# Gated graph message passing over sorted edges, then row normalization

A Trainium2 kernel in Tile, and a series of changes to it. Each change is traced through the code, then its result is given.

Edges are processed in steps of `P` partitions by `K` slots: `PLAIN` = 26 early steps in `early_part`, then `part` for the steps up to `NS`, which also serve some source rows below `HR * HOT` from on-chip tables. GpSimd gathers rows for a later step into a ring of `NZ` = 6 `zbuf` tiles, the Vector and Scalar engines compute the logits and weights, and the Tensor engine adds the weighted rows per node into `bank_a`. Two steps form a block; the sums of each step are copied into the block's tile `"a"`, and a shift matrix carries them into the next step before `own` and `normalize` finish the block. `place`, a generator advanced a little in each step, sorts a set's edges into hot and ordinary ones. Tile orders accesses as the code traces them, and failed checks gathered in `bad` send the whole computation to `any_dst`.

## The kernel

This version passes the check below. Parts that the changes do not touch are left out, as marked.

~~~python
from contextlib import ExitStack, contextmanager
import concourse.bass as bass
import concourse.tile as tile
from concourse import mybir
from concourse.bass import IndirectOffsetOnAxis, ds
from concourse.masks import make_identity
from concourse._compat import with_exitstack
F32 = mybir.dt.float32
BF16 = mybir.dt.bfloat16
F16 = mybir.dt.float16
I32 = mybir.dt.int32
U16 = mybir.dt.uint16
AF = mybir.ActivationFunctionType
OP = mybir.AluOpType
AX = mybir.AxisListType
SP = mybir.EngineType.SP
IN_ORDER = {mybir.EngineType.PE, mybir.EngineType.DVE, mybir.EngineType.Activation}
P = 128
D = 128
K = 8
J = K // 2
KV = 4
BE = K * P
SUB = 2
SW = 56
HALF = 64
AW = 130
ZW = 2 * AW
G = 4
TC = 8
TG = 7
NZ = 6
NW = 4
AHEAD = 4
LEAD = 3
LB = 5
NH = 8
NX = NH // 2
FIRST = P // K
MORE = 10
PLAIN = FIRST + MORE
HS = 16
HR = 40
HT = 2
HB = 8
HX = HB + SUB
RG = 4
HK = HR * HS
HQ = HK // P
HOT = P * HT
LEADS = (0, 1, 2, 2, 3, 4, 5, 6, 6, 7)
NU = 4
BP = J * P
RW = BP + HK
NO = 3
NY = 3
W0 = 4
LISTS = 2
S2 = P // LISTS
CE = 1656
HL = CE // LISTS
WL = HL + 1
BL = BE // LISTS
BPL = BL // 2
HE = HS // LISTS
HKL = HR * HE
BIG = 1 << 14
AREA = 1 << 14
TOP = (1 << 23) + 63 * AREA
MOVES = 9
TAKEN = -float(1 << 26)
NOT = P
EPS = 1e-5
@with_exitstack
# ... lines 75 to 87 left out
):
    nc = tc.nc
    N = x.shape[0]
    E = src.shape[0]
    E1 = PLAIN * BE
    NS = PLAIN - (E1 - E) // CE
    NF = PLAIN + (E - E1) // CE
    TAIL = E - E1 - (NF - PLAIN) * CE
    NK = NS // SUB
    JT = -(-TAIL // (2 * P))
    assert HOT == 256 and SW < AREA // HOT == 64 and -(-N // HOT) < 63 and CE % LISTS == 0 and N * HOT < 1 << 24
    assert N < BIG and HR * HOT <= N and len(LEADS) == HR // RG
    assert HK % P == 0 and HX % SUB == 0 and PLAIN % SUB == 0 and SW < HALF and SUB * HALF == P
    assert NS == NF + 1 and NS % SUB == 0 and TAIL <= BL and SUB == 2
    chunks = [(n0, P, TC) for n0 in range(0, N - P * TC + 1, P * TC)]
    n0 = len(chunks) * P * TC
    while n0 < N:
        t = max(1, (N - n0) // P)
        p_ = min(P, (N - n0) // t)
        chunks.append((n0, p_, t))
        n0 += p_ * t
    const = ctx.enter_context(tc.tile_pool(name="const", bufs=1))
    dram = ctx.enter_context(tc.tile_pool(name="dram", bufs=1, space=bass.MemoryType.DRAM))
    z = dram.tile([N, 2 * D], F32, name="z")
    u_d = dram.tile([N, D], F32, name="u_d")
    ep = ctx.enter_context(tc.tile_pool(name="edges", bufs=1))
    pp = ctx.enter_context(tc.tile_pool(name="placed", bufs=2))
    sets = [(s0, min(S2, NS - s0), min(S2, NF - s0)) for s0 in range(PLAIN, NS, S2)]
    placed = {0: (const.tile([P, K, PLAIN], I32, name="src0"),
                  const.tile([P, K, PLAIN], BF16, name="rel0"), None)}
    def set_of(s):
        s0 = 0 if s < PLAIN else PLAIN + (s - PLAIN) // S2 * S2
        return placed[s0], s - s0
# ... lines 121 to 125 left out
    def load(i):
        s0, n, full = sets[i]
        es = ep.tile([P, WL], I32, name="es")
        ed = ep.tile([P, WL], I32, name="ed")
        dp = ep.tile([P, 1], I32, name="dp")
# ... lines 131 to 148 left out
    of_buf = const.tile([P, HT * RG * HB * HS], F32, name="of")
    tabs = const.tile([P, HR, HT, D], F32, name="tabs")
# ... lines 151 to 169 left out
    wts = const.tile([P, 2, D], F32, name="wts")
# ... lines 171 to 175 left out
    wni = const.tile([P, 2, D], F32, name="wni")
# ... lines 177 to 180 left out
    for name, v in (("w2_r", W2), ("b4_r", b4)):
        rows[name] = const.tile([P, D], F32, name=name)
# ... lines 183 to 185 left out
    b2_c = const.tile([P, 1], F32, name="b2_c")
# ... lines 187 to 190 left out
    ident_b = const.tile([P, P], BF16, name="ident_b")
    iota_row = const.tile([P, P], F32, name="iota_row")
    nc.gpsimd.iota(iota_row, pattern=[[1, P]], base=0, channel_multiplier=0,
                   allow_small_or_imprecise_dtypes=True)
    iota_p = const.tile([P, 1], F32, name="iota_p")
    nc.gpsimd.iota(iota_p, pattern=[[0, 1]], base=0, channel_multiplier=1,
                   allow_small_or_imprecise_dtypes=True)
    lag = const.tile([P, HALF], F32, name="lag")
    nc.gpsimd.iota(lag, pattern=[[-1, HALF]], base=0, channel_multiplier=1,
                   allow_small_or_imprecise_dtypes=True)
    terms = [early(D, BF16) for _ in range(3)]
    rest = early(D)
    b4_t, third = (early(n, BF16)[:HALF + 1] for n in (D, P))
    nc.vector.memset(b4_t, 0.0)
    nc.vector.memset(third, 0.0)
    nc.vector.tensor_copy(terms[0], b4_r)
    nc.vector.tensor_sub(rest, b4_r, terms[0])
    nc.vector.tensor_copy(terms[1], rest)
    nc.vector.tensor_sub(terms[2], rest, terms[1])
    for i, t in enumerate(terms):
        at = slice(i * HALF // 2, i * HALF // 2 + 1)
        nc.vector.tensor_copy(b4_t[at], t[at])
        nc.vector.memset(third[at], 1.0)
    eps_c = const.tile([P, 1], F32, name="eps_c")
    nc.vector.memset(eps_c, EPS)
    ones_r = const.tile([1, P], F32, name="ones_r")
    nc.vector.memset(ones_r, 1.0)
    cps = ctx.enter_context(tc.tile_pool(name="ps_c", bufs=1, space=bass.MemoryType.PSUM))
    fix = cps.tile([P, 512], F32, name="fix")
    iota_f = fix[:, :HALF].rearrange("p (o m) -> p o m", o=1)
    w2_b = fix[:, HALF:HALF + D]
    scratch_d = fix[:, 2 * P:]
    assert HALF + D <= 2 * P - 2 * K and HQ == G + 1
    own_f = const.tile([P, D], F32, name="own_f")
    gate = fix[:, 2 * P - 2 * K:2 * P].rearrange("p (i k) -> p i k", k=K)
    w2_f = w2_r.rearrange("p (o m) -> p o m", o=1)
    oh_all = const.tile([P, NO * RW], F32, name="oh")
    assert NO * BE <= NO * RW
    at_first = const.tile([P, PLAIN // SUB], F32, name="at_first")
    y2_buf = [const.tile([P, D], F32, name=f"y2{i}") for i in range(2 * NY)]
# ... lines 231 to 234 left out
    away = const.tile([P, 1], F32, name="away")
    mine = const.tile([P, 1], F32, name="mine")
    def constants():
# ... lines 238 to 241 left out
        half = const.tile([P, 1], F32, name="half")
# ... lines 243 to 249 left out
        nodes = const.tile([P, HT], F32, name="nodes")
        node_c = const.tile([P, 1], F32, name="node_c")
        nc.vector.tensor_scalar(node_c, iota_p, float(HT), None, op0=OP.mult)
        nc.vector.tensor_scalar(nodes, iota_row[:, :HT], node_c, -1.0, op0=OP.add, op1=OP.mult)
        most = const.tile([P, 1], F32, name="most")
        nc.vector.memset(most, float(SW + HKL))
        return nodes, most
    xw_buf = [const.tile([P, D], F32, name=f"xw{i}") for i in range(5)]
    u_buf = [const.tile([P, D], F32, name=f"u{i}") for i in range(3)]
    for t in xw_buf + u_buf:
        nc.vector.memset(t, 0.0)
    wxh_buf = [const.tile([P, HQ, AW], F32, name=f"wxh{i}") for i in range(3)]
# ... lines 262 to 264 left out
    xT_all = const.tile([P, HX, HK], F32, name="xT")
# ... lines 266 to 272 left out
    hot_src = const.tile([P, NU, RG * HB * HS], F16, name="hot_src")
    hots = {}
    zbuf = [const.tile([P, K, ZW], F32, name=f"zbuf{i}") for i in range(NZ)]
    def pairs(s):
        return J if s < NF else JT
    def slots(s):
        return [h * J + j for h in range(2) for j in range(pairs(s))]
    def ring(s):
        return zbuf[(s - NH + NX) % NZ]
    def own_of(s):
        if s < NH:
            t = zbuf[s // 2].rearrange("p k d -> p (k d)")[:, (s % 2) * K * AW:(s % 2 + 1) * K * AW]
            return t.rearrange("p (k d) -> p k d", d=AW)
        return ring(s)[:, :, D:D + AW]
# ... lines 287 to 297 left out
    def gather(s, eighth=None, behind=None):
        (src_i, _, _), i = set_of(s)
        ks = slots(s)
        if eighth is not None:
            ks = ks[eighth * len(ks) // K:(eighth + 1) * len(ks) // K]
        for k in ks:
            if gathers:
                rest = nc.gpsimd.engine_nop()
                tc.add_manual_dep(
                    rest.ins, gathers[-1].ins.name,
                    mybir.DependencyInfo(mybir.DependencyClass.NoSync, mybir.DependencyReason.DATA),
                    reason="between two gathers")
                gathers.append(rest)
            ins = nc.gpsimd.indirect_dma_start(
                out=rows_of(s)[:, k, :], out_offset=None, in_=z if s >= NH else x,
                in_offset=IndirectOffsetOnAxis(ap=src_i[:, k, i:i + 1], axis=0))
            waits = [(gathers[-1], mybir.DependencyClass.NoSync)] if gathers else []
            at = (s * K + k) * 4 * len(chunks) // (NH * K) - 6
            if s < NH and 0 <= at < len(table_steps):
                waits.append((table_steps[at], mybir.DependencyClass.Sync))
            if behind is not None:
                waits.append((behind, mybir.DependencyClass.Sync))
            for other, kind in waits:
                tc.add_manual_dep(
                    ins.ins, other.ins.name,
                    mybir.DependencyInfo(kind, mybir.DependencyReason.DATA), reason="gathers' pace")
            gathers.append(ins)
    base_f = early(NS)[0:1, :]
    first_c = xT_flat[:, late_at:late_at + NS]
    first_b = const.tile([1, NS], I32, name="first_b")
    step_c = const.tile([P, NK], F32, name="step_c")
    nc.vector.memset(step_c[:, 0:1], 0.0)
    NB = 12
    bad = const.tile([P, 8 + NB * len(sets)], F32, name="bad")
    nc.vector.memset(bad, 0.0)
    def bases(c0, c1, ps):
# ... lines 334 to 337 left out
        pb = ps.tile([P, P * G], F32, name="pxa")[:, :c1 - c0]
# ... lines 339 to 346 left out
    def check_bases():
        nc.vector.tensor_copy(bad[:, 0:1], first_c[:, 0:1])
        nc.vector.tensor_scalar(bad[:, 1:2], first_c[:, NS - 1:], -1.0, float(N - SW),
                                op0=OP.mult, op1=OP.add)
        nc.vector.tensor_reduce(bad[:, 2:3], step_c, AX.X, OP.max)
        nc.vector.tensor_scalar(bad[:, 2:3], bad[:, 2:3], -float(SW), None, op0=OP.add)
        nc.vector.tensor_reduce(bad[:, 3:4], step_c, AX.X, OP.min)
        nc.vector.tensor_scalar(bad[:, 3:4], bad[:, 3:4], -1.0, None, op0=OP.mult)
# ... lines 355 to 366 left out
    def first_turned(t, ps):
# ... lines 368 to 370 left out
        pt = ps.tile([P, P * G], F32, name="pxa")[:, :n]
# ... lines 372 to 375 left out
    def place_first_dst(s0, m, ps, t):
# ... lines 377 to 381 left out
        nc.vector.tensor_tensor(o, pt, spread_k(first_c), op=OP.subtract)
        nc.scalar.activation(placed[0][1][:, :, s0:s0 + m], o, AF.Copy)
        check(o, SW)
    def place(i, scratch, es, ed, dp):
        s0, n, full = sets[i]
        rows = [slice(0, P)] if full == S2 else [slice(h * S2, h * S2 + full) for h in range(LISTS)]
        lists = [slice(h * S2, h * S2 + n) for h in range(LISTS)]
        most = hot_c
        v = nc.vector
        c = ep.tile([P, 24], F32, name="col")
        d0, nxt = ed[:, 0:1], ed[:, HL:]
        v.tensor_scalar(c[:, 0:1], dp, -float(BIG), float(NOT * BIG), op0=OP.mult, op1=OP.add)
        v.tensor_scalar(c[:, 17:18], dp, -float(HOT), float(TOP), op0=OP.mult, op1=OP.add)
        v.tensor_scalar(c[:, 1:2], dp, -float(N - SW), 0.0, op0=OP.add, op1=OP.max)
        v.tensor_scalar(c[:, 1:2], c[:, 1:2], -float(NOT), None, op0=OP.add)
        v.tensor_sub(c[:, 3:4], nxt, d0)
        v.tensor_sub(c[:, 18:19], nxt, dp)
        b = bad[:, 8 + NB * i:8 + NB * (i + 1)]
        v.tensor_scalar(b[:, 0:1], c[:, 18:19], -float(SW - 1), None, op0=OP.add)
        yield "s"
        t = ep.tile([P, WL], F32, name="et")
        nc.scalar.activation(t[:, :HL], ed[:, :HL], AF.Identity, scale=float(BIG), bias=c[:, 0:1])
        left = ep.tile([P, WL], F32, name="ew")
        nc.scalar.activation(left[:, :HL], ed[:, :HL], AF.Identity, scale=float(HOT), bias=c[:, 17:18])
        v.memset(left[:, HL:], 0.0)
        loop = float((NOT - 1) * BIG)
        v.tensor_scalar(t[:, HL:], t[:, HL - 1:HL], -loop, None, op0=OP.add)
        v.tensor_scalar(es[:, HL:], ed[:, HL - 1:HL], float(N - 1), None, op0=OP.min)
        C = -(-HL // 2)
        for j in range(2):
            at = slice(j * C, min(j * C + C, HL))
            m = at.stop - at.start
            step = ep.tile([P, C], F32, name="st")[:, :m]
            v.tensor_sub(step, ed[:, at.start + 1:at.stop + 1], ed[:, at])
            q = ep.tile([P, P * G], F32, name="eq")[:, :m]
# ... lines 417 to 424 left out
        v.memset(b[:, 5:6], 0.0)
        v.tensor_add(t, t, es)
        yield "k"
        key = ep.tile([P, WL], F32, name="ed")
        g = key.bitcast(I32)
        v.tensor_scalar(g, es, HOT.bit_length() - 1, None, op0=OP.logical_shift_right)
        v.scalar_tensor_tensor(key, g, -float(AREA + HOT), es, op0=OP.mult, op1=OP.add)
        yield "k"
        v.tensor_add(left, left, key)
        v.scalar_tensor_tensor(left, t, float(NOT * BIG), left, op0=OP.is_ge, op1=OP.mult)
        yield "k"
        tops = ep.tile([P, WL], F32, name="ed")[:, :HKL].rearrange("p (r e) -> p r e", e=HE)
        for r in range(HR):
            if r:
                turn = left.bitcast(I32)
                v.tensor_scalar(turn, turn, (r ^ (r - 1)) * AREA, None, op0=OP.bitwise_xor)
            eight = tops[:, r, :]
            v.max(eight, left)
            v.tensor_scalar(eight, eight, float(TOP - 1), None, op0=OP.max)
            yield "k"
            v.match_replace(left, eight, left, TAKEN)
            yield "k"
        v.scalar_tensor_tensor(t, left, TAKEN / 2, t, op0=OP.is_ge, op1=OP.mult)
        free = ep.tile([P, WL], F32, name="ew")
        hs = free.bitcast(I32)[:, :2 * HKL].rearrange("p (a m) -> p a m", m=HKL)
        low, high = hs[:, 0, :], hs[:, 1, :]
        v.tensor_scalar(high.rearrange("p (r e) -> p r e", e=HE), tops, -float(TOP), None, op0=OP.add)
        hi = free.bitcast(F16)[:, -HKL:]
        hd = ep.tile([P, P * G], F32, name="eq").bitcast(BF16)
        x = HKL // HQ
        near = hd[:, :HK].rearrange("p (q l x) -> p q l x", q=HQ, l=LISTS)
        v.tensor_scalar(low, high, HOT - 1, None, op0=OP.bitwise_and)
        v.tensor_copy(hi, low)
        v.tensor_scalar(high, high, HOT.bit_length() - 1, 2 * NOT - 1,
                        op0=OP.logical_shift_right, op1=OP.bitwise_and)
        v.tensor_scalar(low, high, float(SW), 0.0, op0=OP.is_ge, op1=OP.add, accum_out=c[:, 15:16])
        for h in range(LISTS):
            v.tensor_scalar(near[:, :, h, :], high.rearrange("p (q x) -> p q x", x=x), c[:, 1:2],
                            float(NOT), op0=OP.add, op1=OP.add)
        hrel = pp.tile([P, S2, HQ], BF16, name="hrel")
        for q0 in range(0, HQ, G):
            yield "p"
            n_q = min(G, HQ - q0)
            pt = scratch()[:, :n_q * P].rearrange("p (q j) -> p q j", q=n_q)
            for q in range(n_q):
                nc.tensor.matmul(pt[:, q, :], hd[:, (q0 + q) * P:(q0 + q + 1) * P], ident_b,
                                 start=True, stop=True)
            for at in (slice(h * S2, (h + 1) * S2) for h in range(LISTS)):
                nc.scalar.activation(hrel[at, :, q0:q0 + n_q].rearrange("p j q -> p q j"), pt[at, :, at],
                                     AF.Copy)
        hot_s = dram.tile([HR // RG, S2, LISTS, RG * HE], F16, name=f"hot_s{i}")
        rows_d = dram.tile([S2, RW], BF16, name=f"off_d{i}")
# ... lines 477 to 484 left out
        w = ep.tile([P, WL], I32, name="ed")
        NC = 4
        C = -(-WL // NC)
        assert 3 * C <= WL - HKL // 2 and 2 * HKL <= WL - HKL // 2
        for j in range(NC):
            at = slice(j * C, min(j * C + C, WL))
            m = at.stop - at.start
            pw = ep.tile([P, 2 * C + 1], F32, name="sc")
# ... lines 493 to 527 left out
        for r in range(MOVES):
            m = 1 << r
            u = ep.tile([P, WL], I32, name="ew" if r % 2 else "et")
            bit = ep.tile([P, WL], I32, name="ed" if r else "ew")
# ... lines 532 to 536 left out
        to = ep.tile([P, WL], I32, name="ed")[:, :BL]
# ... lines 538 to 540 left out
        off = ep.tile([P, P * G], F32, name="eq").bitcast(BF16)[:, :BPL]
# ... lines 542 to 545 left out
        t = ep.tile([P, WL], F32, name="ew")
        nc.scalar.activation(t[:, :BPL], to[:, :, 0], AF.Identity, bias=c[:, 1:2])
        v.tensor_scalar(t[:, BPL:BL], to[:, :, 1], float(NOT), None, op0=OP.is_ge)
        src_i = pp.tile([P, K, S2], I32, name="src_i")
        rel = pp.tile([P, K, S2], BF16, name="rel")
        low = ep.tile([P, WL], I32, name="es")[:, :BL]
# ... lines 552 to 566 left out
    with tc.manual_schedule(engines={SP}), tc.tile_pool(name="work", bufs=2) as wp, tc.tile_pool(
        name="ps_y", bufs=2, space=bass.MemoryType.PSUM
    ) as ps_y, tc.tile_pool(
        name="ps_l", bufs=1, space=bass.MemoryType.PSUM
    ) as ps_l:
# ... lines 572 to 579 left out
        def y_tile():
# ... lines 581 to 583 left out
            return ps_y.tile([P, G, D], F32, name="y")
        def bank(name="pxa"):
            return ps_l.tile([P, P * G], F32, name=name)
# ... lines 587 to 592 left out
        def table_chunk(c, xt):
# ... lines 594 to 596 left out
            for g0 in range(0, m, G):
# ... lines 598 to 606 left out
                pu = ps_l.tile([P, G, D], F32, name="pd")[:np_, :g]
# ... lines 608 to 626 left out
        def after(instructions):
            with ExitStack() as stack:
                for i in instructions:
                    stack.enter_context(tc.issue_after(i.ins))
                yield
        def load_block(b):
# ... lines 633 to 646 left out
            if b * SUB >= PLAIN:
                (_, _, rows_d), i = set_of(b * SUB)
                to_all = wp.tile([P, RW], BF16, name="to_all")
# ... lines 650 to 654 left out
        def load_u(b):
            u = blocks[b]["u"] = u_buf[b % len(u_buf)]
            for h, first in enumerate(blocks[b]["first"]):
                nc.sync.dma_start(u[h * HALF:h * HALF + SW, :], u_d[ds(first, SW), :])
# ... lines 659 to 678 left out
        def place_one_hots():
            turned = const.tile([P, 1], F32, name="turned")
# ... lines 681 to 709 left out
        def spread_y(s):
            d = parts[s]
            d["y"] = []
            for k0 in range(0, K, J):
                y = y_tile() if s < PLAIN - 1 else ps_y.tile([P, G, D], F32, name="y")
                d["y"].append(y)
                if s < NH:
# ... lines 717 to 719 left out
                    xT = next_xT()
                    nc.scalar.activation(xT, px[:, :J, :], AF.Copy)
                    for j in range(J):
                        nc.tensor.matmul(y[:, j, :], xT[:, j, :], wneg, start=j == 0, stop=False,
                                         skip_group_check=True)
                for j in range(J):
                    last = nc.tensor.matmul(y[:, j, :], d["oh"][:, (k0 + j) * P:(k0 + j + 1) * P],
                                            y_of(s), start=s >= NH, stop=True, skip_group_check=s < NH)
            return last
        def one_hot_w(s):
            (_, rel, _), i = set_of(s)
            parts[s]["ow"] = []
            for k0 in range(0, K if s < PLAIN else J, J):
                ow = wp.tile([P, J, HALF], F32, name="ow", bufs=4)
                nc.vector.tensor_tensor(
                    ow, iota_f.to_broadcast([P, J, HALF]),
                    rel[:, k0:k0 + J, i:i + 1].to_broadcast([P, J, HALF]), op=OP.is_equal)
                parts[s]["ow"].append(ow)
        asks = [0]
        def ask(s, behind):
            s += LEAD if s >= PLAIN else AHEAD
            if (NH <= s < PLAIN + AHEAD or PLAIN + AHEAD <= s < NS) and asks[0] < K:
                gather(s, asks[0], behind)
                asks[0] += 1
        def logits(s):
            zs = rows_of(s)
            lg = parts[s]["lg"] = wp.tile([P, K, 1], F32, name="lg")
            y = parts[s]["y"]
            if s < PLAIN:
                for i, h in enumerate(y):
                    if s >= NH:
                        rows = zs[:, i * J:(i + 1) * J, :D]
                        nc.vector.tensor_sub(rows, h, rows)
                        h = rows
                    w2 = (w2_r if s < NH else w2_b).rearrange("p (o d) -> p o d", o=1).to_broadcast([P, J, D])
                    ask(s, nc.vector.scalar_tensor_tensor(h, h, 0.0, w2, op0=OP.max, op1=OP.mult))
                    ask(s, nc.vector.tensor_reduce(lg[:, i * J:(i + 1) * J, 0], h, AX.X, OP.add))
                return
            h = zs[:, :, :D]
            half = h.rearrange("p (i k) d -> p i k d", i=2)
            yy = y[0].rearrange("p (o k) d -> p o k d", o=1)
            ask(s, nc.vector.tensor_sub(half, yy.to_broadcast([P, 2, J, D]), half))
            w2 = w2_b.rearrange("p (o d) -> p o d", o=1)
            ask(s, nc.vector.scalar_tensor_tensor(
                h, h, 0.0, w2.to_broadcast([P, K, D]), op0=OP.max, op1=OP.mult))
            nc.vector.tensor_reduce(lg[:, :, 0], h, AX.X, OP.add)
# ... lines 766 to 789 left out
        def weigh_rest(s, half):
            scale_rows(s, range(KV + half * (K - KV) // 2, KV + (half + 1) * (K - KV) // 2))
# ... lines 792 to 802 left out
        EP = RG * HS
# ... lines 804 to 813 left out
        def hot_tiles(f):
            i0, g, i1, i = f
            w = (i1 - i0) * HS * RG
            of = of_buf.rearrange("p (t e) -> p t e", t=HT)[:, :, :w]
            for t in range(HT):
                nc.scalar.activation(of[:, t, :], hot_src[:, i % NU, :w], AF.Abs,
                                     bias=nodes[:, t:t + 1])
            nc.scalar.activation(of, of, AF.Relu, scale=-1.0, bias=1.0)
        def hot_products(f):
            i0, g, i1, i = f
            w = (i1 - i0) * EP
            of = of_buf.rearrange("p (t e) -> p t e", t=HT)[:, :, :w]
            of = of.rearrange("p t (m r e) -> p t r m e", r=RG, e=HE)
            pd = ps_l.tile([P, G, P], F32, name="pd").rearrange("p g e -> p (g e)")[:, :w]
            to = pd.rearrange("p (m r e) -> p r m e", r=RG, e=HE)
            for q in range(RG):
                for t in range(HT):
                    newest[0] = nc.tensor.matmul(to[:, q], tabs[:, g * RG + q, t, :], of[:, t, q],
                                                 start=t == 0, stop=t == HT - 1)
            return pd
        def hot_out(f, pd):
            i0, g, i1, i = f
            pd = pd.rearrange("p (m l e) -> p m l e", l=LISTS, e=RG * HE)
            to = xT_all.rearrange("p j (q l e) -> p j q l e", q=HQ, l=LISTS)
            q, x = divmod(g * RG * HE, HKL // HQ)
            a = i0
            while a < i1:
                j = (a - PLAIN) % HX
                m = min(i1 - a, HX - j)
                nc.scalar.activation(to[:, j:j + m, q, :, x:x + RG * HE], pd[:, a - i0:a - i0 + m], AF.Copy)
                a += m
        def tables():
            for r in range(0, HR, RG):
                nc.sync.dma_start(
                    tabs[:, r:r + RG], x[r * HOT:(r + RG) * HOT, :].rearrange(
                        "(r p t) d -> p r t d", p=P, t=HT))
# ... lines 850 to 853 left out
        def products_ahead(s, t):
            if t < NS:
                y = ps_y.tile([P, G, D], F32, name="y")
                parts[t]["y"] = [y]
            if s < NS:
                d = parts[s]
                d["hy"], d["hx"], d["hz"] = bank("pxa"), bank("pxb"), bank("last")
                xT = xT_all[:, (s - PLAIN) % HX, :]
            def turned(q):
                nc.tensor.matmul(hot_x(s, q), xT[:, q * P:(q + 1) * P], ident, start=q % G == 0,
                                 stop=False, is_transpose=True, skip_group_check=True)
            def rows(q):
                nc.tensor.matmul(hot_y(s, q), xT[:, q * P:(q + 1) * P], wneg, start=q % G == 0,
                                 stop=False, skip_group_check=True)
            def ends(q):
                newest[0] = nc.tensor.matmul(
                    hot_y(s, q), d["oh"][:, BP + q * P:BP + (q + 1) * P], y_of(s),
                    start=False, stop=True, skip_group_check=True)
            if s < NS:
                for q in range(G):
                    rows(q)
            for q in range(J):
                if s < NS:
                    ends(q)
                if t < NS:
                    newest[0] = nc.tensor.matmul(y[:, q, :], parts[t]["oh"][:, q * P:(q + 1) * P], y_of(t),
                                                 start=True, stop=True)
            if s < NS:
                for q in range(HQ):
                    turned(q)
                for q in range(G, HQ):
                    rows(q)
                    ends(q)
        def hot_logits(s):
            lg = wp.tile([P, HQ, 1], F32, name="lgh")
            for q in range(HQ):
                h = wp.tile([P, D], F32, name="hh", bufs=1)
# ... lines 891 to 894 left out
        def hot_weights(s):
# ... lines 896 to 900 left out
            owh = parts[s]["owh"] = wp.tile([P, HQ, HALF], F32, name="owh", bufs=3)
# ... lines 902 to 904 left out
        def shift(b):
            sh = blocks[b]["sh"] = wp.tile([P, HALF], F32, name="sh")
            if b * SUB < PLAIN:
                nc.vector.tensor_scalar(sh, lag, step_c[:, b:b + 1], None, op0=OP.is_equal)
                return
            nc.scalar.activation(sh, lag, AF.Abs, scale=-1.0, bias=step_c[:, b:b + 1])
            nc.scalar.activation(sh, sh, AF.Relu, scale=-1.0, bias=1.0)
        bank_a = ps_l.tile([P, P * G], F32, name="pa")
        def sums_of(s):
            b, h = divmod(s, SUB)
            return bank_a[h * HALF:(h + 1) * HALF, b % 2 * AW:b % 2 * AW + AW]
        def rows_in(s):
            h = s % SUB
            return slice(h * HALF, (h + 1) * HALF)
        def terms_of(s):
            d, wx = parts[s], own_of(s)
            if s < PLAIN:
                return [(d["ow"][k // J][:, k % J, :], wx[:, k, :]) for k in range(K)]
            return [(d["ow"][0][:, k % J, :], wx[:, k, :]) for k in slots(s)]
        def last_terms_of(s):
            d = parts.pop(s)
            terms = []
            if s >= PLAIN:
                terms += [(d["owh"][:, q, :], d["wxh"][:, q, :]) for q in range(HQ)]
            if s:
                at = rows_in(s - 1)
                terms.append((blocks[s // SUB]["sh"][at], blocks[(s - 1) // SUB]["a"][at]))
            return terms
        def add_up(s, t):
            both = []
            if s is not None:
                terms = terms_of(s)
                both.append([(sums_of(s), *x, i == 0, s == 0 and i == len(terms) - 1)
                             for i, x in enumerate(terms)])
            if t is not None:
                terms = last_terms_of(t)
                both.append([(sums_of(t), *x, False, i == len(terms) - 1) for i, x in enumerate(terms)])
            for i in range(max(len(x) for x in both)):
                for x in both:
                    if i < len(x):
                        to, one, w, first, last = x[i]
                        newest[0] = nc.tensor.matmul(to, one, w, start=first, stop=last)
            if t is not None:
                b, h = divmod(t, SUB)
                if h == 0:
                    blocks[b]["a"] = wp.tile([P, AW], F32, name="a", bufs=3)
                nc.scalar.activation(blocks[b]["a"][rows_in(t)], sums_of(t), AF.Copy)
        def own(b):
            d = blocks[b]
            a = d["a"]
            plain = b * SUB < PLAIN
            sw = wp.tile([P, 2], F32, name="sw")
            nc.scalar.activation(sw, a[:, D:], AF.Copy, bias=1.0)
            newest_act[0] = nc.scalar.activation(own_f, d["xw"], AF.Copy, scale=sw[:, 0:1])
            d["deg"] = a[:, D + 1:] if plain else sw[:, 1:]
        rooted = []
        minus = const.tile([P, LB], F32, name="minus")
# ... lines 962 to 968 left out
        def normalize(b):
            root()
            d = blocks[b]
            mine = own_f
            nc.vector.tensor_sub(mine, mine, d["a"][:, :D])
            if not batch:
                batch.append((wp.tile([P, LB, 2], F32, name="mv"), []))
            mv, of = batch[0]
            i = len(of)
            v = wp.tile([P, D], F32, name="v", bufs=LB + 1)
            nc.vector.scalar_tensor_tensor(
                v, d["u"], d["deg"], mine, op0=OP.mult, op1=OP.add)
            st = wp.tile([P, nc.vector.BN_STATS_DIM], F32, name="st")
            nc.vector.bn_stats(st, v)
            nc.vector.bn_aggr(mv[:, i, :], st)
            of.append((d["first"], v))
            left = NK - 1 - b
            if len(of) == LB or left < 3:
                m = len(of)
                sd = wp.tile([P, LB], F32, name="sd")
                for p in (
                        lambda: nc.gpsimd.tensor_scalar(sd[:, :m], mv[:, :m, 1], EPS, None, op0=OP.add),
                        lambda: nc.gpsimd.tensor_tensor(sd[:, :m], sd[:, :m], minus[:, :m], op=OP.pow)):
                    p = p()
                    tc.add_manual_dep(
                        p.ins, gathers[-1].ins.name,
                        mybir.DependencyInfo(mybir.DependencyClass.NoSync, mybir.DependencyReason.DATA),
                        reason="between two gathers")
                    gathers.append(p)
                rooted.append((sd, mv, of))
                batch.clear()
            if left < 3:
                root()
            for _ in range(min(1 if left >= 12 else 3, len(ready))):
                first, vb, mean, rstd = ready.pop(0)
                o = wp.tile([P, D], F32, name="o", bufs=2)
                nc.vector.tensor_scalar(o, vb, mean, rstd, op0=OP.subtract, op1=OP.mult)
                nc.sync.dma_start(out[ds(first[0], SW), :], o[:SW])
                nc.sync.dma_start(out[ds(first[1], SW), :], o[HALF:HALF + SW])
            assert left or not ready
# ... lines 1009 to 1012 left out
        def chunk():
            c = len(done)
            xts.extend(table_load(i) for i in range(len(xts), min(c + 3, len(chunks))))
            done.append(table_chunk(c, xts[c]))
        first = place_first_src(0, FIRST, ps_l, src_f)
        gathered = [0]
        def gather_first():
            while gathered[0] < AHEAD and (gathered[0] + 1) * len(chunks) <= (len(done) + 1) * NH:
                gather(gathered[0])
                gathered[0] += 1
# ... lines 1023 to 1036 left out
        steps = [place(0, lambda: bank("last"), *loaded), "k"]
        def advance(kinds, n=1):
            for _ in range(n):
                if steps[0] is None or steps[1] not in kinds:
                    return
                steps[1] = next(steps[0], None)
                if steps[1] is None:
                    steps[0] = None
        while len(done) < len(chunks):
            chunk()
            gather_first()
            with after(done[-1]):
                advance("ksnmp", 5)
        with after(done[7]):
            bases(FIRST, NS, ps_l)
            check_bases()
            place_first_src(FIRST, MORE, ps_l, src_g)
            place_first_dst(FIRST, MORE, ps_l, dst_g)
        turns = {max(s0 - S2 - 2 * AHEAD, PLAIN): i for i, (s0, _, _) in enumerate(sets) if i}
        edges = {}
        with after(done[9]):
# ... lines 1058 to 1061 left out
        opened = []
        rest_of = fetches[len(LEADS):]
        tiled = []
        def due_at(s, lead):
            return [f for f in rest_of if f[0] - lead == s]
        credit = [0.0]
        cost = {"k": 0.85, "s": 3.5, "m": 2.25, "n": 4.5, "z": 0.0, "p": 0.0, None: 0.0}
        def spend(kinds, most=NS):
            while most and credit[0] > 0 and steps[0] is not None and steps[1] in kinds:
                credit[0] -= cost[steps[1]]
                advance(kinds)
                most -= 1
        def early_part(s):
            b, h = divmod(s, SUB)
            if s == NH:
                tables()
            credit[0] = min(credit[0] + 5.5, 5.5) if s < PLAIN - 5 else 200.0
            spend("k" if s < NH else "ksnmp")
            if s == PLAIN - 4:
                credit[0] = 200.0
                spend("ksnmzp")
                assert steps[0] is None
                credit[0] = 0.0
            now = 2 * (s - (PLAIN - 9))
            due = fetches[now:now + 2] if 0 <= now < len(LEADS) else []
            for f in due + [f for f in rest_of if max(f[0] - 5, PLAIN - 3) == s]:
                hot_load(f)
            if h == 0:
# ... lines 1090 to 1096 left out
            asks[0] = 0
            if s + AHEAD < NH:
                gather(s + AHEAD)
            one_hot_w(s)
            logits(s)
            if s + 1 < PLAIN:
                spread_y(s + 1)
# ... lines 1104 to 1107 left out
            weigh(s)
            if s + 2 < PLAIN and h == 0:
                one_hot(s + 2)
            if h == 0:
                shift(b)
            if s:
                add_up(s - 1, s - 2 if s > 1 else None)
            if h and b:
                own(b - 1)
            if h == 0 and b > 1:
                normalize(b - 2)
            for f in due:
                hot_tiles(f)
                hot_out(f, hot_products(f))
            if tiled:
                f = tiled.pop()
                opened.append((f, hot_products(f)))
            if opened:
                hot_out(*opened.pop())
            now = due_at(s, 3)
            for f in now[:-1]:
                hot_tiles(f)
                hot_out(f, hot_products(f))
            for f in now[-1:]:
                hot_tiles(f)
                if s == PLAIN - 1:
                    opened.append((f, hot_products(f)))
                else:
                    tiled.append(f)
            if s + 2 >= PLAIN:
                one_hot(PLAIN + 2 * h)
        for s in range(PLAIN):
            early_part(s)
        load_u(PLAIN // SUB - 1)
        normalize(PLAIN // SUB - 2)
        add_up(PLAIN - 1, PLAIN - 2)
        add_up(None, PLAIN - 1)
        own(PLAIN // SUB - 1)
        normalize(PLAIN // SUB - 1)
        def part(s):
            b, h = divmod(s, SUB)
            asks[0] = 0
            credit[0] = min(credit[0] + (2.3 if s < PLAIN + S2 else 2.02), 6.0)
            if s in turns:
                edges[s + 3] = turns[s], load(turns[s])
            if s in edges:
                i, loaded = edges.pop(s)
                assert steps[0] is None
                steps[:] = place(i, lambda: bank("last"), *loaded), "k"
            for f in rest_of:
                if f[0] - 5 == s:
                    hot_load(f)
            if h == 0:
                fetch(b + 2)
                if b - 1 in blocks and "u" not in blocks[b - 1]:
                    load_u(b - 1)
            ended = h == 1 and PLAIN // SUB <= b - 1 < NK
            closed = h == 0 and PLAIN // SUB <= b - 2 < NK
            if opened:
                hot_out(*opened.pop())
            now = due_at(s, 3)
            if now:
# ... lines 1170 to 1172 left out
            if PLAIN <= s - 1 < NS:
                add_up(s - 1, s - 2 if s - 2 >= PLAIN else None)
            if s == NS:
                add_up(None, NS - 1)
            if now:
                opened.append((now[0], hot_products(now[0])))
            if s < NS:
                open_gate(s)
                gate_sums(s)
            if s < NS:
# ... lines 1183 to 1187 left out
                if now[1:]:
                    hot_out(*opened.pop())
                    hot_tiles(now[1])
                weigh_rest(s, 1)
                advance("p")
                products_ahead(s + 1, s + 2)
                if now[1:]:
                    opened.append((now[1], hot_products(now[1])))
            if ended and s < NS:
                own(b - 1)
            if h == 0 and s + 4 < NS:
                one_hot(s + 4, (0,))
            if h == 0 and s < NS:
                shift(b)
            if h == 1 and s + 3 < NS:
                one_hot(s + 3, (1,))
            if closed:
                normalize(b - 2)
            if s == NS:
                own(NK - 1)
                normalize(NK - 1)
            ask(s, newest_act[0])
            spend("ksnmz")
        with tc.manual_schedule(engines=IN_ORDER):
            for s in range(PLAIN, NS + 1):
                part(s)
    bad_i = const.tile([P, 1], I32, name="bad_i")
    with tc.tile_pool(name="post_ps", bufs=1, space=bass.MemoryType.PSUM) as pps:
        one = const.tile([P, 1], F32, name="one")
        nc.vector.tensor_reduce(one, bad, AX.X, OP.max)
        pb = pps.tile([P, P], F32, name="pb2")
        nc.tensor.transpose(pb, one.to_broadcast([P, P]), ident)
        nc.vector.tensor_reduce(one, pb, AX.X, OP.max)
        nc.vector.tensor_scalar(bad_i, one, 0.0, None, op0=OP.is_gt)
    flag = nc.values_load(bad_i[0:1, 0:1], min_val=0, max_val=1)
    with tc.If(flag > 0):
        any_dst(tc, x, out, src, dst, wneg, wts, b1, W2, b2_c, b4, b4_r, ident, iota_row, iota_p, eps_c)
def any_dst(tc, x, out, src, dst, wneg, wts, b1, W2, b2_c, b4, b4_r, ident, iota_row, iota_p, eps_c):
    nc = tc.nc
    N = x.shape[0]
    E = src.shape[0]
    NT = -(-N // P)
    NF = N // P
    NR = (NT + 1) * P
# ... lines 1232 to 1234 left out
    with tc.tile_pool(name="g_dram", bufs=1, space=bass.MemoryType.DRAM) as dram:
        z = dram.tile([NR, 2 * D], F32, name="z")
        acc = dram.tile([NR, AW], F32, name="acc")
        with tc.tile_pool(name="g_pre", bufs=1) as ep:
            ZW = 3 * AW
            zero = ep.tile([P, ZW], F32, name="zero")
# ... lines 1241 to 1248 left out
        with tc.tile_pool(name="g_tab", bufs=2) as tp, tc.tile_pool(
            name="g_tab_ps", bufs=2, space=bass.MemoryType.PSUM
        ) as tps:
            for t0, nt, n in groups:
                xs = tp.tile([P, TG, D], F32, name="gx")
# ... lines 1254 to 1258 left out
                ny = tp.tile([P, TG, D], F32, name="gny")
                for j in range(nt):
                    px = tps.tile([P, P], F32, name="gpx")
                    nc.tensor.transpose(px[:, :n], xs[:n, j, :], ident[:n, :n])
                    xT = tp.tile([P, P], F32, name="gxT")
                    nc.scalar.activation(xT[:, :n], px[:, :n], AF.Copy)
                    py = tps.tile([P, D], F32, name="gpy")
# ... lines 1266 to 1268 left out
        with tc.tile_pool(name="gen1", bufs=1) as g1, tc.tile_pool(
            name="gen", bufs=2
        ) as gp, tc.tile_pool(name="gen_ps", bufs=2, space=bass.MemoryType.PSUM) as gps:
            lower = g1.tile([P, P], F32, name="lower")
            nc.vector.tensor_scalar(lower, iota_row, iota_p, None, op0=OP.is_lt)
            spare = g1.tile([P, 1], F32, name="spare")
            nc.vector.tensor_scalar(spare, iota_p, float(N), None, op0=OP.add)
            b1_r = g1.tile([P, D], F32, name="b1_r")
            w2_r = g1.tile([P, D], F32, name="w2_r")
# ... lines 1278 to 1280 left out
            def block(e0, n_k, n_p):
                n_e = n_k * n_p
                si = gp.tile([P, K], I32, name="gsi")
                di = gp.tile([P, K], I32, name="gdi")
# ... lines 1285 to 1288 left out
                df = gp.tile([P, K], F32, name="gdf")
                nc.vector.tensor_copy(df[:n_p, :n_k], di[:n_p, :n_k])
                for k, n in enumerate([n_p] * n_k):
                    zs = gp.tile([P, 2 * D], F32, name="gzs")
                    zd = gp.tile([P, 2 * D], F32, name="gzd")
# ... lines 1294 to 1297 left out
                    h = gp.tile([P, D], F32, name="gh")
                    nc.vector.tensor_sub(h[:n], zs[:n, :D], zd[:n, :D])
                    nc.vector.tensor_add(h[:n], h[:n], b1_r[:n])
                    hs = gp.tile([P, D], F32, name="ghs")
                    lg = gp.tile([P, 1], F32, name="glg")
                    nc.vector.scalar_tensor_tensor(
                        hs[:n], h[:n], 0.0, w2_r[:n], op0=OP.max, op1=OP.mult, accum_out=lg[:n])
                    m = gp.tile([P, AW], F32, name="gm")
# ... lines 1306 to 1309 left out
                    pd = gps.tile([P, P], F32, name="gpd")
                    nc.tensor.transpose(pd[:, :n], df[:n, k:k + 1].to_broadcast([n, P]),
                                        ident[:n, :n])
                    same = gp.tile([P, P], F32, name="gsame")
                    nc.vector.tensor_scalar(same[:n, :n], pd[:n, :n], df[:n, k:k + 1], None,
                                            op0=OP.is_equal)
                    pm = gps.tile([P, AW], F32, name="gpm")
                    nc.tensor.matmul(pm[:n], same[:n, :n], m[:n], start=True, stop=True)
                    a = gp.tile([P, AW], F32, name="ga")
                    nc.scalar.activation(a[:n], pm[:n], AF.Copy)
                    e = gp.tile([P, P], F32, name="ge")
                    c = gp.tile([P, 4], F32, name="gc")
# ... lines 1322 to 1327 left out
                    to = gp.tile([P, 1], I32, name="gto")
# ... lines 1329 to 1339 left out
        with tc.tile_pool(name="g_fin", bufs=2) as fp, tc.tile_pool(
            name="g_fin_ps", bufs=2, space=bass.MemoryType.PSUM
        ) as fps:
            for t0, nt, n in groups:
                for j in range(nt):
                    r0 = (t0 + j) * P
                    a = fp.tile([P, AW], F32, name="fa")
                    nc.sync.dma_start(a[:n], acc[r0:r0 + n, :])
                    xs = fp.tile([P, D], F32, name="fx")
                    nc.sync.dma_start(xs[:n], x[r0:r0 + n, :])
                    px = fps.tile([P, P], F32, name="fpx")
                    nc.tensor.transpose(px[:, :n], xs[:n], ident[:n, :n])
                    xT = fp.tile([P, P], F32, name="fxT")
                    nc.scalar.activation(xT[:, :n], px[:, :n], AF.Copy)
                    py = fps.tile([P, D], F32, name="fpy")
                    nc.tensor.matmul(py[:n], xT[:, :n], wts[:, 1, :], start=True, stop=True)
                    u = fp.tile([P, D], F32, name="fu")
                    nc.vector.tensor_add(u[:n], py[:n], b4_r[:n])
                    sw = fp.tile([P, 1], F32, name="fsw")
                    nc.vector.tensor_scalar(sw[:n], a[:n, D:D + 1], 1.0, None, op0=OP.add)
                    v = fp.tile([P, D], F32, name="fv")
# ... lines 1361 to 1364 left out
                    st = fp.tile([P, nc.vector.BN_STATS_DIM], F32, name="fst")
                    nc.vector.bn_stats(st[:n], v[:n])
                    mv = fp.tile([P, 2], F32, name="fmv")
                    nc.vector.bn_aggr(mv[:n], st[:n])
                    sd = fp.tile([P, 1], F32, name="fsd")
                    nc.scalar.activation(sd[:n], mv[:n, 1:2], AF.Sqrt, bias=eps_c[:n])
                    nc.vector.reciprocal(sd[:n], sd[:n])
                    o = fp.tile([P, D], F32, name="fo")
# ... lines 1373 to 1375 left out
_INS = ['x', 'src', 'dst', 'L0_gnn_W1', 'L0_gnn_b1', 'L0_gnn_W2', 'L0_gnn_b2', 'L0_gnn_W4', 'L0_gnn_b4']
def kernel(**inputs):
# ... lines 1378 to 1382 left out
    for name in _INS:
        a = _np.ascontiguousarray(inputs[name])
        arrays[f"in_{name}_dram"] = a
        args.append(nc.dram_tensor(f"in_{name}_dram", a.shape, mybir.dt.from_np(a.dtype), kind="ExternalInput").ap())
    shape = tuple(inputs['x'].shape)
    args.append(nc.dram_tensor("out_0_dram", shape, F32, kind="ExternalOutput").ap())
# ... lines 1389 to 1393 left out
~~~

## The check

Each version is built for the chip and then run in the instruction-level simulator with its race detector on. The run must end, and the outputs must be finite and agree with the reference within bounds. A version can fail by a data race (a PSUM bank conflict among them), a semaphore race, a deadlock, NaN or inf, wrong values, a read of memory that it has not written, or a refusal by the build. The simulator fills memory that was never written with NaN and refuses most reads of bytes that still belong to an earlier tile. Tile gives a tile its slot at its first write; tiles of one tag take their slots in the order in which the code first writes them, while other ready work may be reordered; a deadlock over slots is found when the kernel is built.

## Change 1, to the kernel above

~~~diff
--- before.py
+++ after.py
@@ -730,7 +730,7 @@
             (_, rel, _), i = set_of(s)
             parts[s]["ow"] = []
             for k0 in range(0, K if s < PLAIN else J, J):
-                ow = wp.tile([P, J, HALF], F32, name="ow", bufs=4)
+                ow = wp.tile([P, J, HALF], F32, name="ow", bufs=6)
                 nc.vector.tensor_tensor(
                     ow, iota_f.to_broadcast([P, J, HALF]),
                     rel[:, k0:k0 + J, i:i + 1].to_broadcast([P, J, HALF]), op=OP.is_equal)
@@ -919,12 +919,14 @@
         def terms_of(s):
             d, wx = parts[s], own_of(s)
             if s < PLAIN:
-                return [(d["ow"][k // J][:, k % J, :], wx[:, k, :]) for k in range(K)]
+                return [(d["ow"][0][:, k, :], wx[:, k, :]) for k in range(J)]
             return [(d["ow"][0][:, k % J, :], wx[:, k, :]) for k in slots(s)]
         def last_terms_of(s):
             d = parts.pop(s)
             terms = []
-            if s >= PLAIN:
+            if s < PLAIN:
+                terms += [(d["ow"][1][:, k, :], own_of(s)[:, J + k, :]) for k in range(J)]
+            else:
                 terms += [(d["owh"][:, q, :], d["wxh"][:, q, :]) for q in range(HQ)]
             if s:
                 at = rows_in(s - 1)
@@ -934,8 +936,7 @@
             both = []
             if s is not None:
                 terms = terms_of(s)
-                both.append([(sums_of(s), *x, i == 0, s == 0 and i == len(terms) - 1)
-                             for i, x in enumerate(terms)])
+                both.append([(sums_of(s), *x, i == 0, False) for i, x in enumerate(terms)])
             if t is not None:
                 terms = last_terms_of(t)
                 both.append([(sums_of(t), *x, False, i == len(terms) - 1) for i, x in enumerate(terms)])
@@ -948,7 +949,12 @@
                 b, h = divmod(t, SUB)
                 if h == 0:
                     blocks[b]["a"] = wp.tile([P, AW], F32, name="a", bufs=3)
-                nc.scalar.activation(blocks[b]["a"][rows_in(t)], sums_of(t), AF.Copy)
+                summed.append(t)
+        summed = []
+        def copy_sums():
+            while summed:
+                t = summed.pop(0)
+                nc.scalar.activation(blocks[t // SUB]["a"][rows_in(t)], sums_of(t), AF.Copy)
         def own(b):
             d = blocks[b]
             a = d["a"]
@@ -1097,6 +1103,9 @@
             asks[0] = 0
             if s + AHEAD < NH:
                 gather(s + AHEAD)
+            if s:
+                add_up(s - 1, s - 2 if s > 1 else None)
+                copy_sums()
             one_hot_w(s)
             logits(s)
             if s + 1 < PLAIN:
@@ -1110,8 +1119,6 @@
                 one_hot(s + 2)
             if h == 0:
                 shift(b)
-            if s:
-                add_up(s - 1, s - 2 if s > 1 else None)
             if h and b:
                 own(b - 1)
             if h == 0 and b > 1:
@@ -1141,13 +1148,15 @@
         load_u(PLAIN // SUB - 1)
         normalize(PLAIN // SUB - 2)
         add_up(PLAIN - 1, PLAIN - 2)
+        copy_sums()
         add_up(None, PLAIN - 1)
+        copy_sums()
         own(PLAIN // SUB - 1)
         normalize(PLAIN // SUB - 1)
         def part(s):
             b, h = divmod(s, SUB)
             asks[0] = 0
-            credit[0] = min(credit[0] + (2.3 if s < PLAIN + S2 else 2.02), 6.0)
+            credit[0] = min(credit[0] + (3.3 if s < PLAIN + S2 else 2.85), 6.0)
             if s in turns:
                 edges[s + 3] = turns[s], load(turns[s])
             if s in edges:
@@ -1173,6 +1182,7 @@
             if PLAIN <= s - 1 < NS:
                 add_up(s - 1, s - 2 if s - 2 >= PLAIN else None)
             if s == NS:
+                copy_sums()
                 add_up(None, NS - 1)
             if now:
                 opened.append((now[0], hot_products(now[0])))
@@ -1189,10 +1199,12 @@
                     hot_out(*opened.pop())
                     hot_tiles(now[1])
                 weigh_rest(s, 1)
+                copy_sums()
                 advance("p")
                 products_ahead(s + 1, s + 2)
                 if now[1:]:
                     opened.append((now[1], hot_products(now[1])))
+            copy_sums()
             if ended and s < NS:
                 own(b - 1)
             if h == 0 and s + 4 < NS:
@@ -1207,7 +1219,7 @@
                 own(NK - 1)
                 normalize(NK - 1)
             ask(s, newest_act[0])
-            spend("ksnmz")
+            spend("kcbsnmz")
         with tc.manual_schedule(engines=IN_ORDER):
             for s in range(PLAIN, NS + 1):
                 part(s)
~~~

The change defers four of each early step's eight terms to `last_terms_of`, moves `add_up` ahead of `one_hot_w`, splits the copy of the sums into `copy_sums`, and widens `ow` and the credit. Two things are to be checked: whether `own_of(s - 2)` is read before a gather refills that `zbuf`, and whether every reader of `blocks[b]["a"]` follows the `copy_sums` that writes its rows.

At early step `s`, `add_up(s - 1, s - 2 if s > 1 else None)` reads slots 0 to 3 of `own_of(s - 1)` and, through `last_terms_of`, slots 4 to 7 of `own_of(s - 2)`. The step's gathers are for `s + AHEAD`, and `ring(s + 4)` is `zbuf[s % 6]`. For `s - 2 >= NH`, `own_of(s - 2)` lies in that same tile. `add_up` now stands before `logits(s)`, which holds the step's first `ask`, so Tile orders the reads before the refill. `zbuf[3]`, shared by steps 6 and 7, is refilled for step 13 in step 9, after step 9 opens with `last_terms_of(7)`. `one_hot_w(s)` follows these reads, leaving three `ow` tiles live in six slots.

`copy_sums()` follows each early `add_up`, so the rows of `s - 2` exist before `own(b - 1)` and before the next step's `last_terms_of(s - 1)`. After the loop each `add_up` has its own copy. In `part` two calls precede `own(b - 1)`, and at `s == NS` one separates `add_up(NS - 1, NS - 2)` from `add_up(None, NS - 1)`. Every reader follows its writer.

Verdict: it passes the check.

Result: the version passed the check.

## Change 2, on top of change 1

~~~diff
--- before.py
+++ after.py
@@ -68,7 +68,9 @@
 AREA = 1 << 14
 TOP = (1 << 23) + 63 * AREA
 MOVES = 9
-TAKEN = -float(1 << 26)
+LOW = 9
+UNIT = 2.0 ** -23
+REL = HOT << LOW
 NOT = P
 EPS = 1e-5
 @with_exitstack
@@ -95,7 +97,7 @@
     TAIL = E - E1 - (NF - PLAIN) * CE
     NK = NS // SUB
     JT = -(-TAIL // (2 * P))
-    assert HOT == 256 and SW < AREA // HOT == 64 and -(-N // HOT) < 63 and CE % LISTS == 0 and N * HOT < 1 << 24
+    assert HOT == 256 and SW + 1 < AREA // HOT == 64 and AREA << LOW == 1 << 23 and WL <= 2 << LOW and -(-N // HOT) < 63 and CE % LISTS == 0 and N * HOT < 1 << 24
     assert N < BIG and HR * HOT <= N and len(LEADS) == HR // RG
     assert HK % P == 0 and HX % SUB == 0 and PLAIN % SUB == 0 and SW < HALF and SUB * HALF == P
     assert NS == NF + 1 and NS % SUB == 0 and TAIL <= BL and SUB == 2
@@ -211,6 +213,9 @@
         at = slice(i * HALF // 2, i * HALF // 2 + 1)
         nc.vector.tensor_copy(b4_t[at], t[at])
         nc.vector.memset(third[at], 1.0)
+    places = const.tile([P, 1 << LOW], I32, name="places")
+    nc.gpsimd.iota(places, pattern=[[1, 1 << LOW]], base=0, channel_multiplier=0)
+    nc.vector.tensor_scalar(places, places, 1 << 29, None, op0=OP.bitwise_or)
     eps_c = const.tile([P, 1], F32, name="eps_c")
     nc.vector.memset(eps_c, EPS)
     ones_r = const.tile([1, P], F32, name="ones_r")
@@ -391,7 +396,7 @@
         c = ep.tile([P, 24], F32, name="col")
         d0, nxt = ed[:, 0:1], ed[:, HL:]
         v.tensor_scalar(c[:, 0:1], dp, -float(BIG), float(NOT * BIG), op0=OP.mult, op1=OP.add)
-        v.tensor_scalar(c[:, 17:18], dp, -float(HOT), float(TOP), op0=OP.mult, op1=OP.add)
+        v.tensor_scalar(c[:, 17:18], dp, -float(HOT), float(TOP + HOT), op0=OP.mult, op1=OP.add)
         v.tensor_scalar(c[:, 1:2], dp, -float(N - SW), 0.0, op0=OP.add, op1=OP.max)
         v.tensor_scalar(c[:, 1:2], c[:, 1:2], -float(NOT), None, op0=OP.add)
         v.tensor_sub(c[:, 3:4], nxt, d0)
@@ -433,31 +438,41 @@
         v.tensor_add(left, left, key)
         v.scalar_tensor_tensor(left, t, float(NOT * BIG), left, op0=OP.is_ge, op1=OP.mult)
         yield "k"
+        turn = left.bitcast(I32)
+        for e in range(0, WL, 1 << LOW):
+            at = slice(e, min(e + (1 << LOW), WL))
+            v.scalar_tensor_tensor(turn[:, at], turn[:, at], LOW, places[:, :at.stop - e],
+                                   op0=OP.logical_shift_left, op1=OP.bitwise_or)
+        was = ep.tile([P, WL], F32, name="es")
+        v.tensor_scalar(was.bitcast(I32), turn, (HR - 1) << 23, None, op0=OP.bitwise_xor)
+        yield "k"
         tops = ep.tile([P, WL], F32, name="ed")[:, :HKL].rearrange("p (r e) -> p r e", e=HE)
         for r in range(HR):
             if r:
-                turn = left.bitcast(I32)
-                v.tensor_scalar(turn, turn, (r ^ (r - 1)) * AREA, None, op0=OP.bitwise_xor)
+                v.tensor_scalar(turn, turn, (r ^ (r - 1)) << 23, None, op0=OP.bitwise_xor)
             eight = tops[:, r, :]
             v.max(eight, left)
-            v.tensor_scalar(eight, eight, float(TOP - 1), None, op0=OP.max)
-            yield "k"
-            v.match_replace(left, eight, left, TAKEN)
-            yield "k"
-        v.scalar_tensor_tensor(t, left, TAKEN / 2, t, op0=OP.is_ge, op1=OP.mult)
+            v.tensor_scalar(eight, eight, -UNIT, 1.0, op0=OP.add, op1=OP.max)
+            yield "c"
+            v.tensor_scalar(left, left, eight[:, HE - 1:], None, op0=OP.min)
+            yield "k" if r < HR - 1 else "b"
+        v.tensor_tensor(left, left, was, op=OP.is_equal)
+        v.tensor_mul(t, left, t)
         free = ep.tile([P, WL], F32, name="ew")
         hs = free.bitcast(I32)[:, :2 * HKL].rearrange("p (a m) -> p a m", m=HKL)
         low, high = hs[:, 0, :], hs[:, 1, :]
-        v.tensor_scalar(high.rearrange("p (r e) -> p r e", e=HE), tops, -float(TOP), None, op0=OP.add)
+        v.tensor_scalar(tops, tops, UNIT * (1 - REL), None, op0=OP.add)
         hi = free.bitcast(F16)[:, -HKL:]
         hd = ep.tile([P, P * G], F32, name="eq").bitcast(BF16)
         x = HKL // HQ
         near = hd[:, :HK].rearrange("p (q l x) -> p q l x", q=HQ, l=LISTS)
-        v.tensor_scalar(low, high, HOT - 1, None, op0=OP.bitwise_and)
+        found = tops.bitcast(I32).rearrange("p r e -> p (r e)")
+        v.tensor_scalar(low, found, LOW, HOT - 1, op0=OP.logical_shift_right, op1=OP.bitwise_and)
         v.tensor_copy(hi, low)
-        v.tensor_scalar(high, high, HOT.bit_length() - 1, 2 * NOT - 1,
+        v.tensor_scalar(high, found, REL.bit_length() - 1, AREA // HOT - 1,
                         op0=OP.logical_shift_right, op1=OP.bitwise_and)
         v.tensor_scalar(low, high, float(SW), 0.0, op0=OP.is_ge, op1=OP.add, accum_out=c[:, 15:16])
+        v.scalar_tensor_tensor(high, low, float(NOT), high, op0=OP.mult, op1=OP.add)
         for h in range(LISTS):
             v.tensor_scalar(near[:, :, h, :], high.rearrange("p (q x) -> p q x", x=x), c[:, 1:2],
                             float(NOT), op0=OP.add, op1=OP.add)
@@ -1052,7 +1067,7 @@
             chunk()
             gather_first()
             with after(done[-1]):
-                advance("ksnmp", 5)
+                advance("kcbsnmp", 5)
         with after(done[7]):
             bases(FIRST, NS, ps_l)
             check_bases()
@@ -1071,7 +1086,7 @@
         def due_at(s, lead):
             return [f for f in rest_of if f[0] - lead == s]
         credit = [0.0]
-        cost = {"k": 0.85, "s": 3.5, "m": 2.25, "n": 4.5, "z": 0.0, "p": 0.0, None: 0.0}
+        cost = {"k": 1.85, "c": 0.65, "b": 6.0, "s": 2.6, "m": 2.85, "n": 4.8, "z": 0.5, "p": 0.0, None: 0.0}
         def spend(kinds, most=NS):
             while most and credit[0] > 0 and steps[0] is not None and steps[1] in kinds:
                 credit[0] -= cost[steps[1]]
@@ -1081,11 +1096,11 @@
             b, h = divmod(s, SUB)
             if s == NH:
                 tables()
-            credit[0] = min(credit[0] + 5.5, 5.5) if s < PLAIN - 5 else 200.0
-            spend("k" if s < NH else "ksnmp")
+            credit[0] = min(credit[0] + 8.0, 8.0) if s < PLAIN - 5 else 400.0
+            spend("kc" if s < NH else "kcbsnmp")
             if s == PLAIN - 4:
-                credit[0] = 200.0
-                spend("ksnmzp")
+                credit[0] = 400.0
+                spend("kcbsnmzp")
                 assert steps[0] is None
                 credit[0] = 0.0
             now = 2 * (s - (PLAIN - 9))
@@ -1182,7 +1197,6 @@
             if PLAIN <= s - 1 < NS:
                 add_up(s - 1, s - 2 if s - 2 >= PLAIN else None)
             if s == NS:
-                copy_sums()
                 add_up(None, NS - 1)
             if now:
                 opened.append((now[0], hot_products(now[0])))
~~~

The change replaces `match_replace` in `place` with a clamp on packed keys compared with `was`, recosts the steps, and drops `copy_sums()` before `add_up(None, NS - 1)`. Two things are to be checked: whether `found` yields the hot index and relative node that were packed into `left`, and whether the `"a"` rows of step `NS - 2` are written before `last_terms_of(NS - 1)` uses them.

In round `r` an edge of table `r` has exponent 127 and the mantissa (rel + 1) * 2^17 + low * 2^9 + place. `tops` holds it less one `UNIT`. Adding `UNIT * (1 - REL)`, with `REL` = 2^17, restores that unit and removes the extra node, so a shift of 9 under mask 255 gives low and a shift of 17 under mask 63 gives rel. An empty place, 1.0, becomes 1 - 2^-6 + 2^-23 and decodes to 0 and 62; 62 is at least `SW` = 56, so `NOT` is added to it. The decoding holds.

At `s == NS`, `add_up(NS - 1, NS - 2)` runs first. `NS` is even, so step `NS - 2` opens block `NK - 1`: it makes a new tile `"a"` and only appends to `summed`. `add_up(None, NS - 1)` follows directly, and `last_terms_of(NS - 1)` hands `blocks[(s - 1) // SUB]["a"][at]`, rows 0 to 63 of that tile, to a matmul. The remaining `copy_sums()` calls stand further down. The tag has three slots and 13 early blocks alone have used them, so the matmul reads bytes that still belong to an earlier block's sums.

Verdict: it reads memory that it has not written, or goes out of bounds.

Result: the version read memory that it had not written, or went out of bounds.

~~~text
RuntimeError: Attempt to read data for sbuf tensor a_37421 (id: 3366) accessed memory that's potentially conflicting with
  - a_36850 (line 966, id: 3288)
~~~

## Change 3, on top of change 1

~~~diff
--- before.py
+++ after.py
@@ -68,7 +68,9 @@
 AREA = 1 << 14
 TOP = (1 << 23) + 63 * AREA
 MOVES = 9
-TAKEN = -float(1 << 26)
+LOW = 9
+UNIT = 2.0 ** -23
+REL = HOT << LOW
 NOT = P
 EPS = 1e-5
 @with_exitstack
@@ -95,7 +97,7 @@
     TAIL = E - E1 - (NF - PLAIN) * CE
     NK = NS // SUB
     JT = -(-TAIL // (2 * P))
-    assert HOT == 256 and SW < AREA // HOT == 64 and -(-N // HOT) < 63 and CE % LISTS == 0 and N * HOT < 1 << 24
+    assert HOT == 256 and SW + 1 < AREA // HOT == 64 and AREA << LOW == 1 << 23 and WL <= 2 << LOW and -(-N // HOT) < 63 and CE % LISTS == 0 and N * HOT < 1 << 24
     assert N < BIG and HR * HOT <= N and len(LEADS) == HR // RG
     assert HK % P == 0 and HX % SUB == 0 and PLAIN % SUB == 0 and SW < HALF and SUB * HALF == P
     assert NS == NF + 1 and NS % SUB == 0 and TAIL <= BL and SUB == 2
@@ -211,6 +213,9 @@
         at = slice(i * HALF // 2, i * HALF // 2 + 1)
         nc.vector.tensor_copy(b4_t[at], t[at])
         nc.vector.memset(third[at], 1.0)
+    places = const.tile([P, 1 << LOW], I32, name="places")
+    nc.gpsimd.iota(places, pattern=[[1, 1 << LOW]], base=0, channel_multiplier=0)
+    nc.vector.tensor_scalar(places, places, 1 << 29, None, op0=OP.bitwise_or)
     eps_c = const.tile([P, 1], F32, name="eps_c")
     nc.vector.memset(eps_c, EPS)
     ones_r = const.tile([1, P], F32, name="ones_r")
@@ -391,7 +396,7 @@
         c = ep.tile([P, 24], F32, name="col")
         d0, nxt = ed[:, 0:1], ed[:, HL:]
         v.tensor_scalar(c[:, 0:1], dp, -float(BIG), float(NOT * BIG), op0=OP.mult, op1=OP.add)
-        v.tensor_scalar(c[:, 17:18], dp, -float(HOT), float(TOP), op0=OP.mult, op1=OP.add)
+        v.tensor_scalar(c[:, 17:18], dp, -float(HOT), float(TOP + HOT), op0=OP.mult, op1=OP.add)
         v.tensor_scalar(c[:, 1:2], dp, -float(N - SW), 0.0, op0=OP.add, op1=OP.max)
         v.tensor_scalar(c[:, 1:2], c[:, 1:2], -float(NOT), None, op0=OP.add)
         v.tensor_sub(c[:, 3:4], nxt, d0)
@@ -433,31 +438,41 @@
         v.tensor_add(left, left, key)
         v.scalar_tensor_tensor(left, t, float(NOT * BIG), left, op0=OP.is_ge, op1=OP.mult)
         yield "k"
+        turn = left.bitcast(I32)
+        for e in range(0, WL, 1 << LOW):
+            at = slice(e, min(e + (1 << LOW), WL))
+            v.scalar_tensor_tensor(turn[:, at], turn[:, at], LOW, places[:, :at.stop - e],
+                                   op0=OP.logical_shift_left, op1=OP.bitwise_or)
+        was = ep.tile([P, WL], F32, name="es")
+        v.tensor_scalar(was.bitcast(I32), turn, (HR - 1) << 23, None, op0=OP.bitwise_xor)
+        yield "k"
         tops = ep.tile([P, WL], F32, name="ed")[:, :HKL].rearrange("p (r e) -> p r e", e=HE)
         for r in range(HR):
             if r:
-                turn = left.bitcast(I32)
-                v.tensor_scalar(turn, turn, (r ^ (r - 1)) * AREA, None, op0=OP.bitwise_xor)
+                v.tensor_scalar(turn, turn, (r ^ (r - 1)) << 23, None, op0=OP.bitwise_xor)
             eight = tops[:, r, :]
             v.max(eight, left)
-            v.tensor_scalar(eight, eight, float(TOP - 1), None, op0=OP.max)
-            yield "k"
-            v.match_replace(left, eight, left, TAKEN)
-            yield "k"
-        v.scalar_tensor_tensor(t, left, TAKEN / 2, t, op0=OP.is_ge, op1=OP.mult)
+            v.tensor_scalar(eight, eight, -UNIT, 1.0, op0=OP.add, op1=OP.max)
+            yield "c"
+            v.tensor_scalar(left, left, eight[:, HE - 1:], None, op0=OP.min)
+            yield "k" if r < HR - 1 else "b"
+        v.tensor_tensor(left, left, was, op=OP.is_equal)
+        v.tensor_mul(t, left, t)
         free = ep.tile([P, WL], F32, name="ew")
         hs = free.bitcast(I32)[:, :2 * HKL].rearrange("p (a m) -> p a m", m=HKL)
         low, high = hs[:, 0, :], hs[:, 1, :]
-        v.tensor_scalar(high.rearrange("p (r e) -> p r e", e=HE), tops, -float(TOP), None, op0=OP.add)
+        v.tensor_scalar(tops, tops, UNIT * (1 - REL), None, op0=OP.add)
         hi = free.bitcast(F16)[:, -HKL:]
         hd = ep.tile([P, P * G], F32, name="eq").bitcast(BF16)
         x = HKL // HQ
         near = hd[:, :HK].rearrange("p (q l x) -> p q l x", q=HQ, l=LISTS)
-        v.tensor_scalar(low, high, HOT - 1, None, op0=OP.bitwise_and)
+        found = tops.bitcast(I32).rearrange("p r e -> p (r e)")
+        v.tensor_scalar(low, found, LOW, HOT - 1, op0=OP.logical_shift_right, op1=OP.bitwise_and)
         v.tensor_copy(hi, low)
-        v.tensor_scalar(high, high, HOT.bit_length() - 1, 2 * NOT - 1,
+        v.tensor_scalar(high, found, REL.bit_length() - 1, AREA // HOT - 1,
                         op0=OP.logical_shift_right, op1=OP.bitwise_and)
         v.tensor_scalar(low, high, float(SW), 0.0, op0=OP.is_ge, op1=OP.add, accum_out=c[:, 15:16])
+        v.scalar_tensor_tensor(high, low, float(NOT), high, op0=OP.mult, op1=OP.add)
         for h in range(LISTS):
             v.tensor_scalar(near[:, :, h, :], high.rearrange("p (q x) -> p q x", x=x), c[:, 1:2],
                             float(NOT), op0=OP.add, op1=OP.add)
@@ -1052,7 +1067,7 @@
             chunk()
             gather_first()
             with after(done[-1]):
-                advance("ksnmp", 5)
+                advance("kcbsnmp", 5)
         with after(done[7]):
             bases(FIRST, NS, ps_l)
             check_bases()
@@ -1071,7 +1086,7 @@
         def due_at(s, lead):
             return [f for f in rest_of if f[0] - lead == s]
         credit = [0.0]
-        cost = {"k": 0.85, "s": 3.5, "m": 2.25, "n": 4.5, "z": 0.0, "p": 0.0, None: 0.0}
+        cost = {"k": 1.85, "c": 0.65, "b": 6.0, "s": 2.6, "m": 2.85, "n": 4.8, "z": 0.5, "p": 0.0, None: 0.0}
         def spend(kinds, most=NS):
             while most and credit[0] > 0 and steps[0] is not None and steps[1] in kinds:
                 credit[0] -= cost[steps[1]]
@@ -1081,11 +1096,11 @@
             b, h = divmod(s, SUB)
             if s == NH:
                 tables()
-            credit[0] = min(credit[0] + 5.5, 5.5) if s < PLAIN - 5 else 200.0
-            spend("k" if s < NH else "ksnmp")
+            credit[0] = min(credit[0] + 8.0, 8.0) if s < PLAIN - 5 else 400.0
+            spend("kc" if s < NH else "kcbsnmp")
             if s == PLAIN - 4:
-                credit[0] = 200.0
-                spend("ksnmzp")
+                credit[0] = 400.0
+                spend("kcbsnmzp")
                 assert steps[0] is None
                 credit[0] = 0.0
             now = 2 * (s - (PLAIN - 9))
~~~

The change packs key and position into `left`, replaces `match_replace` by a `min` against the eighth maximum, finds untaken edges by comparing with `was`, and recosts the steps. Two things are to be checked: whether `left` equals `was` after the last round exactly at the edges no round took, and whether `found` decodes `tops` into the hot index and relative node, empty places included.

After the shift by 9 and the OR with `places`, a key's exponent is 64 + (63 ^ table), and round `r` has XORed `r` into it. Only table `r` then reaches 127, with values of at least 1 + 2^-6; masked edges sit at 64 + r. The eighth maximum less one `UNIT`, or 1.0 where fewer than eight exist, is the limit for `min`. A taken key is above it and gets a different mantissa; an untaken one is at or below it and keeps its bits. Equal keys would need one source and node repeated exactly 512 places apart, which with edges sorted by node takes a node with over 512 edges in one list. The XORs add up to `HR - 1`, the value applied to `was`, so equality marks the untaken edges.

`tops` holds 1 plus ((rel + 1) * 2^17 + low * 2^9 + place - 1) units. `UNIT * (1 - REL)` removes 2^17 units and returns the one. Bits 9 to 16 of `found` are then low, and bits 17 to 22 are rel, at most 55. An empty 1.0 becomes 1 - 2^-6 + 2^-23, whose fields are 0 and 62. Since 62 >= `SW`, it is counted and raised by `NOT` to 190, beyond every node column.

Verdict: it passes the check.

Result: the version passed the check.

## Change 4, on top of change 3

~~~diff
--- before.py
+++ after.py
@@ -1118,9 +1118,6 @@
             asks[0] = 0
             if s + AHEAD < NH:
                 gather(s + AHEAD)
-            if s:
-                add_up(s - 1, s - 2 if s > 1 else None)
-                copy_sums()
             one_hot_w(s)
             logits(s)
             if s + 1 < PLAIN:
@@ -1134,6 +1131,8 @@
                 one_hot(s + 2)
             if h == 0:
                 shift(b)
+            if s:
+                add_up(s - 1, s - 2 if s > 1 else None)
             if h and b:
                 own(b - 1)
             if h == 0 and b > 1:
~~~

The change moves `add_up` in `early_part` from before `one_hot_w` to after `shift`, and removes the `copy_sums` call beside it. Two things are to be checked: whether the matmuls on the second half of `own_of(s - 2)` precede the gather that `logits(s)` asks into that `zbuf`, and whether `blocks[b]["a"]` is written before `own` and `last_terms_of` read it.

`asks[0]` is 0 when `logits(s)` begins, and its four `ask` calls for `s < PLAIN` pass eighths 0 to 3 of step `s + 4`, which are slots 0 to 3 of `zbuf[s % 6]`. From `s` = 10 that tile is also `own_of(s - 2)`, and `add_up` is now traced after these gathers. The deferred terms read `own_of(s)[:, J + k, :]`, slots 4 to 7, so the gathers asked in `logits` do not cover them, but those that `weigh(s)` asks, eighths 4 to 7 of step `s + 4`, do, and they too are now traced before `add_up`.

`add_up` itself no longer copies anything: it makes the tile and runs `summed.append(t)`. With the call removed, `early_part` never empties `summed`; the first `copy_sums()` stands after the loop over all 26 steps. Step 2 runs `add_up(1, 0)`, which makes `blocks[0]["a"]` and queues 0. Step 3 runs `add_up(2, 1)`, and `last_terms_of(1)` appends `blocks[(s - 1) // SUB]["a"][at]`, rows 0 to 63 of block 0's tile, as a matmul operand. No instruction has written that tile or any earlier tile of its tag. The matmul therefore reads memory without data, and `own(0)` in the same step would read the same empty tile.

Verdict: it reads memory that it has not written, or goes out of bounds.

Result: the version read memory that it had not written, or went out of bounds.

~~~text
RuntimeError: Attempt to read data for sbuf tensor a_1500 (id: 85) accessed memory that's uninitialized
~~~
